# A change to a kernel

A Trainium2 kernel in raw Bass. Each change is traced through the code before it is run; then its result is given, and at the end why.

## The inputs

The reference program's inputs, by name, type and shape:

~~~text
r_dense: float32 [2048, 13]
r_sparse: int32 [2048, 26]
L0_rec_tables: float32 [26, 1250, 32]
L0_rec_lin_sparse_w: float32 [26, 1250]
L0_rec_lin_dense_w: float32 [13]
L0_rec_conv1_w: float32 [128, 676]
L0_rec_conv1_b: float32 [128]
L0_rec_conv2_w: float32 [128, 1664]
L0_rec_conv2_b: float32 [128]
L0_rec_cin_w: float32 [128, 1]
L0_rec_cin_b: float32 [1]
L0_rec_W1: float32 [845, 1024]
L0_rec_b1: float32 [1024]
L0_rec_W2: float32 [1024, 512]
L0_rec_b2: float32 [512]
L0_rec_W3: float32 [512, 256]
L0_rec_b3: float32 [256]
L0_rec_deep_w: float32 [256, 1]
L0_rec_deep_b: float32 [1]
L0_rec_bias: float32 [1]
~~~

## The kernel

This version passes the check below. Parts that the changes do not touch are left out, as marked.

~~~python
from contextlib import ExitStack
import numpy as np
import concourse.bass as bass
from concourse import mybir
F32 = mybir.dt.float32
F32R = mybir.dt.float32r
I32 = mybir.dt.int32
ALU = mybir.AluOpType
ACT = mybir.ActivationFunctionType
AX_X = mybir.AxisListType.X
P = 128
B, M, V, D, ND = 2048, 26, 1250, 32, 13
ROW = D + 1
TILES = B // P
STEP_D = 8
STEPS = D // STEP_D
Q = STEP_D // 2
COLS = STEP_D * P
CHUNK = 512
H = 64
PAIRS = M // 2
K1 = 3
NU = PAIRS + K1
F1N, F2N, F3N = 1024, 512, 256
KD = 7
DEEP_ROWS = M * ROW + ND
LAST_E = M * ROW - (KD - 1) * P
LAST_K = LAST_E + ND
GROUPS = B // CHUNK
QUARTER = P // 4
PAIR_ROWS = ((1, slice(QUARTER, 3 * QUARTER)), (0, slice(0, QUARTER)), (0, slice(3 * QUARTER, P)))
def second_of_pair(p):
    return int(QUARTER <= p < 3 * QUARTER)
ACCS = [(0, m) for m in range(F1N // P)] + [(1, m) for m in range(F2N // P)] + [(2, m) for m in range(F3N // P)]
LAYER_ROWS = (KD, F1N // P, F2N // P)
HIDDEN = (F1N + F2N) // P
assert len(ACCS) % 2 == 0
PER_GROUP = 16
ORDER = [0, 1, 2, 3, 8, 4, 5, 9, 6, 7, 10, 11, 12]
BY_PE = (3, 4, 6, 7, 9, 10)
assert sorted(ORDER) == list(range(PAIRS))
BY_DMA = tuple(n for n in range(PAIRS) if n not in BY_PE)
STEP_WORK = (
# ... lines 44 to 54 left out
LEFT = STEP_WORK[1][1]
SL_DEEP = 1
DEEP_PARTS = range(0, 3), range(3, 5), range(5, KD)
SLOTS = 3
PRO_FILLS = 6
DUMPS = 2
def step_fills(sl, ahead):
    fills = [use for kind, what in STEP_WORK if kind == "fill" for use in what]
    if ahead == 0 and sl == STEPS - 1:
        fills = [use for use in fills if not is_k(use)]
    if ahead == 0 or sl != SL_DEEP:
        fills = [use for use in fills if not is_d(use)]
    return fills
def is_k(use):
    return isinstance(use, tuple) and use[0] == "K"
def is_d(use):
    return isinstance(use, tuple) and use[0] == "D"
def is_product(use):
    return isinstance(use, int)
def group_of(n):
    return int(2 * ORDER[n] >= PER_GROUP)
assert all(group_of(BY_PE[i]) != group_of(BY_PE[i + 1]) for i in range(0, len(BY_PE), 2))
def fill_at(sl, use, ahead):
    return sum(len(step_fills(i, ahead)) for i in range(sl)) + step_fills(sl, ahead).index(use)
def before(place, ahead):
    past = [(-1, use) for use in step_fills(STEPS - 1, 1)]
    here = [(sl, use) for sl in range(STEPS) for use in step_fills(sl, ahead)]
    return (past + here)[len(past) + place - SLOTS]
TILE_FILLS = sum(len(step_fills(sl, 1)) for sl in range(STEPS))
assert TILE_FILLS % SLOTS == 0 and PRO_FILLS % SLOTS == 0
AHEAD = 6, 15, 23
assert AHEAD[-1] <= M
ROW_LOADS = 4
def feature_pairs():
    rows = [(k, p) for k in range(K1) for p in range(P)]
    pairs = {(0, h): (h, h) for h in range(M)}
    free = [r for r in rows if r not in pairs]
    for h in range(M):
        for m in range(h + 1, M):
            pairs[free.pop(0)] = (h, m)
    return pairs
def build(nc, table, sparse, dense_t, lin_dense, pair_a, pair_b, diag_a, diag_b, w2rows, conv1_b, conv2_b,
          cin_w, scalars, W1, b1, W2, b2, W3, b3, deep_w, select, low_rows, ident_f, out):
    with ExitStack() as ctx:
        def sb(name, shape, dt=F32):
            return ctx.enter_context(nc.sbuf_tensor(name, shape, dt))
        def pb(name, shape, dt=F32):
            return ctx.enter_context(nc.psum_tensor(name, shape, dt))
        def sem(name):
            return ctx.enter_context(nc.semaphore(name))
        deep_t = sb("deep_t", [P, KD, B])
# ... lines 106 to 122 left out
        IDX_N = TILES * M
        def at_start(n, first_col, pattern, **sizes):
            return sum2[:, first_col:first_col + n].rearrange(pattern, **sizes)
# ... lines 126 to 134 left out
        def sc(name, shape, dt=F32):
            return cin.enter_context(nc.sbuf_tensor(name, shape, dt))
        idx_all = sc("idx_all", [P, TILES, M], I32)
        idx_stage = sc("idx_stage", [P, M], I32)
        emb = sc("emb", [P, M, ROW])
        low_of = sc("low_of", [P, 1])
        x0_raw = [sc(f"x0_raw{i}", [P, CHUNK]) for i in range(2)]
        x0_high = sc("x0_high", [P, CHUNK], F32R)
        x0_less = sc("x0_less", [P, CHUNK])
        sel = sc("sel", [P, NU, P], F32R)
        w1s = sc("w1s", [P, K1, P])
        w2s = sc("w2s", [P, PAIRS, H])
        sq = [sc(f"sq{k}", [P, COLS]) for k in range(K1)]
        hp = [sc(f"hp{i}", [P, COLS]) for i in range(len(BY_PE))]
        xb = [sc(f"xb{i}", [P, COLS]) for i in range(len(BY_DMA))]
        x0t = [sc(f"x0t{i}", [P, CHUNK], F32R) for i in range(STEPS)]
        xk = [sc(f"xk{i}", [P, COLS]) for i in range(2)]
        r1 = sc("r1", [P, STEPS, CHUNK])
        r2 = sc("r2", [P, STEPS, CHUNK])
        cin.close()
        x_hi = sb("x_hi", [P, KD, CHUNK], F32R)
        x_lo = sb("x_lo", [P, KD, CHUNK], F32R)
# ... lines 157 to 163 left out
        bc = [pb(f"bc{i}", [P, COLS]) for i in range(SLOTS)]
        xn = pb("xn", [P, CHUNK])
        y2 = pb("y2", [P, CHUNK])
        x0_rows = nc.dram_tensor("x0_rows", (TILES, M * ROW, P), F32, kind="Internal").ap()
        idx_loaded = sem("idx_loaded")
        ident_loaded = sem("ident_loaded")
        sel_loaded = sem("sel_loaded")
        w1_loaded = sem("w1_loaded")
# ... lines 172 to 178 left out
        pads_cleared = sem("pads_cleared")
# ... lines 180 to 184 left out
        gathered = sem("gathered")
        lin_done = sem("lin_done")
        x0_loaded = [sem(f"x0_loaded{i}") for i in range(2)]
        x0_rounded = sem("x0_rounded")
        x0t_made = sem("x0t_made")
        deep_copied = sem("deep_copied")
        dumped = sem("dumped")
        spread = [sem(f"spread{i}") for i in range(len(BY_DMA))]
        filled = sem("filled")
# ... lines 194 to 200 left out
        r1_step = sem("r1_step")
        r2_step = sem("r2_step")
# ... lines 203 to 213 left out
        ALL_STEPS = TILES * STEPS
        def filled_by(t, sl, use, ahead):
            return t * TILE_FILLS + (PRO_FILLS + fill_at(sl, use, ahead) + 1)
        def slot_of(sl, use, ahead):
            return fill_at(sl, use, ahead) % SLOTS
        def squared_by(s, k):
            return s * K1 + (K1 + k + 1)
        def multiplied_by(s, n):
            return s * PAIRS + (n + 1)
        def contracted_by(s, n):
            return s * PAIRS + (n + 1)
        def k_contracted_by(s, c):
            return s * 2 + (2 + c + 1)
        def product(n):
            return hp[BY_PE.index(n)] if n in BY_PE else xb[BY_DMA.index(n)]
        GATHERED = 16 * M
        DEEP_N = len(DEEP_PARTS)
        FOLDS = 2
        SUMS = STEPS - 1 + FOLDS
        def over_tiles(eng, tile):
            tile(0, True, 2)
            with eng.Fori(1, TILES - 2) as t:
                tile(t, False, 2)
            tile(TILES - 2, False, 1)
            tile(TILES - 1, False, 0)
        N_ACC = len(ACCS)
        def over_groups(eng, group):
            group(0, True, False)
            with eng.Fori(1, GROUPS - 1) as g:
                group(g, False, False)
            group(GROUPS - 1, False, True)
        X_AFTER = {F1N // P + i: range(2 * i, min(2 * i + 2, KD)) for i in range(-(-KD // 2))}
        def x_tile(k):
            return slice(0, LAST_K if k == KD - 1 else P)
        def weights_by(g, a):
            return g * (16 * N_ACC // 2) + 16 * (a // 2 + 1)
        block = ctx.enter_context(nc.Block())
        IDENT_LOADED, SEL_LOADED, W1_LOADED, W2_LOADED, DEEP_LOADED, END_LOADED = 32, 32, 80, 48, 64, 112
        @block.sync
        def _(sp):
            sp.dma_start(raw_idx, sparse.rearrange("(t p) m -> p t m", p=P)).then_inc(idx_loaded, 16)
            sp.dma_start(idf[:, :], ident_f).then_inc(ident_loaded, 16)
            sp.dma_start(low_of[:, :], low_rows).then_inc(ident_loaded, 16)
            for i in range(2):
                half = slice(i * NU // 2, (i + 1) * NU // 2)
                sp.dma_start(hp[i][:, :].rearrange("p (u o) -> p u o", o=P), select[:, half, :]).then_inc(sel_loaded, 16)
            for dst, src in ((bias1[:, :], conv1_b.rearrange("(p o) -> p o", o=1)), (w1a, pair_a), (w1b, pair_b),
                             (da, diag_a), (db, diag_b)):
                sp.dma_start(dst, src).then_inc(w1_loaded, 16)
            sp.dma_start(w2s[:, :, :], w2rows).then_inc(w2_loaded, 16)
            for c in range(2):
                sp.dma_start(bias2[H * c:H * c + H, :], conv2_b[H:2 * H].rearrange("(p o) -> p o", o=1)).then_inc(w2_loaded, 16)
            for dst, src in ((deep_t[LAST_E:LAST_K, KD - 1, :], dense_t),
                             (bd1[:, :], b1), (bd2[:, :], b2), (bd3[:, :], b3)):
# ... lines 268 to 275 left out
            def load_weights(a):
                layer, m = ACCS[a]
                sp.dma_start(w_raw[a % 2][:, 0:LAYER_ROWS[layer], :], (W1, W2, W3)[layer][m]).then_inc(w_loaded[a % 2], 16)
            load_weights(0)
            def hold():
                sp.sem_inc(sp_held, 1)
            def dump(t):
                sp.wait_ge(deep_copied, t * DEEP_N + DEEP_N)
                hold()
                cols = bass.ds(t * P, P)
                sp.dma_start(x0_rows[bass.ds(t, 1), 0:(KD - 1) * P, :].rearrange("t (k p) b -> p (t k) b", p=P),
                             deep_t[:, 0:KD - 1, cols]).then_inc(dumped, 16)
                sp.dma_start(x0_rows[bass.ds(t, 1), (KD - 1) * P:M * ROW, :].rearrange("t p b -> p (t b)"),
                             deep_t[0:LAST_E, KD - 1, cols]).then_inc(dumped, 16)
            def await_dump(t):
                sp.wait_ge(dumped, t * (16 * DUMPS) + 16 * DUMPS)
                hold()
            def load_rows(t, sl):
                for c in range(2):
                    first = sl * STEP_D + c * Q
                    rows = x0_rows[bass.ds(t, 1), :, :].rearrange("t (m e) b -> (t m) e b", e=ROW)
                    src = rows[:, first:first + Q, :].rearrange("m d b -> m (d b)")
                    for half in range(2):
                        start = H * c + half
                        sp.dma_start(x0_raw[sl % 2][start:start + 2 * M:2, :], src).then_inc(x0_loaded[sl % 2], 16)
            def spread_by_dma(t, sl, i):
                for f, parts in PAIR_ROWS:
                    first = (2 * ORDER[BY_DMA[i]] + f) * ROW + sl * STEP_D
                    row = x0_rows[bass.ds(t, 1), first:first + STEP_D, :].rearrange("t d b -> t (d b)")
                    sp.dma_start(xb[i][parts, :], row.to_broadcast([parts.stop - parts.start, COLS])).then_inc(spread[i], 16)
            def tile(t, is_first, ahead):
                for sl in range(STEPS):
                    s = t * STEPS + sl
                    for i, n in enumerate(BY_DMA):
                        if not (is_first and sl == 0):
                            sp.wait_ge(contracted, contracted_by(s - 1, n))
                            hold()
                        spread_by_dma(t, sl, i)
                    if sl == SL_DEEP + 1 and ahead > 0:
                        await_dump(t + 1)
                    if sl < 2 or ahead > 0:
                        sp.wait_ge(x0t_made, s + 1)
                        hold()
                        load_rows(t + (sl + 2) // STEPS, (sl + 2) % STEPS)
                    if sl == SL_DEEP and ahead > 0:
                        dump(t + 1)
            dump(0)
            await_dump(0)
            sp.wait_ge(pads_cleared, 2)
            for sl in range(2):
                load_rows(0, sl)
            over_tiles(sp, tile)
            sp.wait_ge(contracted, ALL_STEPS * PAIRS)
            load_weights(1)
            def deep_group(g, is_first, is_last):
                for a in range(N_ACC):
                    if not (is_last and a + 2 >= N_ACC):
                        sp.wait_ge(w_low, g * N_ACC + (a + 1))
                        hold()
                        load_weights((a + 2) % N_ACC)
            over_groups(sp, deep_group)
            sp.wait_ge(row_ready, GROUPS)
            sp.dma_start(out.rearrange("(g n) -> g n", n=CHUNK),
                         orow[0:32 * (GROUPS - 1) + 1:32, :]).then_inc(stored, 16)
            sp.wait_ge(stored, 16)
        @block.gpsimd
        def _(pool):
            nc.gpsimd.iota(field_base, [[0, TILES], [V, M]], base=0, channel_multiplier=0).then_inc(iota_done, 1)
            for x in x0_raw:
                nc.gpsimd.memset(x[:, :], 0.0).then_inc(pads_cleared, 1)
            def hold():
                pool.sem_inc(pool_held, 1)
            def stage(t):
                hold()
                nc.gpsimd.tensor_copy(idx_stage[:, :], idx_all[:, bass.ds(t, 1), :].rearrange("p a m -> p (a m)")).then_inc(idx_staged, 1)
                pool.wait_ge(idx_staged, t + 1)
                hold()
            def gather(fields):
                for m in fields:
                    nc.gpsimd.indirect_dma_start(
                        out=emb[:, m, :], out_offset=None, in_=table,
                        in_offset=bass.IndirectOffsetOnAxis(ap=idx_stage[:, m:m + 1], axis=0)).then_inc(gathered, 16)
            def make_x0t(s, sl):
                pool.wait_ge(x0_rounded, s + 1)
                nc.gpsimd.tensor_tensor(x0t[sl][:, :], x0_high[:, :], x0_less[:, :], ALU.add).then_inc(x0t_made, 1)
            def add_up(t, sl, r, step, read, each, out_sum):
                s = t * STEPS + sl
                pool.wait_ge(read, s * each + each)
                if sl > 1:
                    pool.wait_ge(step, t * SUMS + (sl - 1))
                nc.gpsimd.tensor_tensor(r[:, 0, :], r[:, 0, :], r[:, sl, :], ALU.add).then_inc(step, 1)
                if sl == STEPS - 1:
                    pool.wait_ge(step, t * SUMS + (STEPS - 1))
                    nc.gpsimd.tensor_tensor(r[:, 0, 0:2 * P], r[:, 0, 0:2 * P], r[:, 0, 2 * P:4 * P], ALU.add).then_inc(step, 1)
                    pool.wait_ge(step, t * SUMS + STEPS)
                    nc.gpsimd.tensor_tensor(out_sum[:, bass.ds(t * P, P)], r[:, 0, 0:P], r[:, 0, P:2 * P], ALU.add).then_inc(step, 1)
            pool.wait_ge(idx_step, 4)
            stage(0)
            gather(range(M))
            def free_emb(t, dense_turned):
                pool.wait_ge(filled, dense_turned)
                pool.wait_ge(lin_done, t + 1)
                stage(t + 1)
            for sl in range(2):
                make_x0t(sl, sl)
            free_emb(0, DEEP_N)
            gather(range(AHEAD[2]))
            def tile(t, is_first, ahead):
                def next_x0t(sl):
                    s = t * STEPS + sl
                    if sl >= 2:
                        pool.wait_ge(filled, filled_by(t, sl - 2, BY_PE[-1], ahead))
                    elif not is_first:
                        pool.wait_ge(filled, filled_by(t - 1, sl + 2, BY_PE[-1], 1))
                    if sl < 2 or ahead > 0:
                        make_x0t(s + 2, (sl + 2) % STEPS)
                if ahead > 0:
                    gather(range(AHEAD[2], M))
                if not is_first:
                    add_up(t - 1, STEPS - 1, r2, r2_step, y2_read, 1, sum2)
                next_x0t(0)
                add_up(t, 1, r1, r1_step, xn_read, 2, sum1)
                next_x0t(1)
                if ahead > 1:
                    free_emb(t + 1, filled_by(t, SL_DEEP, ("D", DEEP_N - 1), ahead))
                    gather(range(AHEAD[0]))
                add_up(t, 2, r1, r1_step, xn_read, 2, sum1)
                add_up(t, 1, r2, r2_step, y2_read, 1, sum2)
                next_x0t(2)
                if ahead > 1:
                    gather(range(AHEAD[0], AHEAD[1]))
                add_up(t, 3, r1, r1_step, xn_read, 2, sum1)
                next_x0t(3)
                add_up(t, 2, r2, r2_step, y2_read, 1, sum2)
                if ahead > 1:
                    gather(range(AHEAD[1], AHEAD[2]))
# ... lines 412 to 414 left out
        def _(dve):
            dve.wait_ge(idx_loaded, 16)
            nc.vector.tensor_scalar(wrapped, raw_idx, 0.0, float(V), ALU.is_lt, ALU.mult).then_inc(idx_step, 1)
            dve.wait_ge(idx_step, 1)
            nc.vector.tensor_tensor(wrapped, wrapped, raw_idx, ALU.add).then_inc(idx_step, 1)
# ... lines 420 to 433 left out
            dve.wait_ge(w1_step, 5)
            nc.vector.tensor_scalar(w1s[0:M, 0, :], w1s[0:M, 0, :], 4.0, None, ALU.mult).then_inc(w1_step, 1)
            dve.wait_ge(w1_step, 6)
            nc.vector.tensor_tensor(w1s[0:M, 0, :], w1s[0:M, 0, :], diag, ALU.add).then_inc(w1_step, 1)
            dve.wait_ge(end_loaded, END_LOADED)
            nc.vector.tensor_reduce(bias_out[:, :], sc3[:, :], AX_X, ALU.add).then_inc(bias_summed, 1)
            def sum_linear(t):
                dve.wait_ge(gathered, t * GATHERED + GATHERED)
                nc.vector.tensor_reduce(lin_sum[:, bass.ds(t, 1)], emb[:, 0:M, D], AX_X, ALU.add).then_inc(lin_done, 1)
            sum_linear(0)
            def tile(t, is_first, ahead):
                for sl in range(STEPS):
                    s = t * STEPS + sl
                    start = is_first and sl == 0
                    for n in range(PAIRS):
                        if n == 0:
                            dve.wait_ge(xk_made, s * 2 + 2)
                        if n in BY_PE:
                            dve.wait_ge(filled, filled_by(t, sl, n, ahead))
                            if not start:
                                dve.wait_ge(contracted, contracted_by(s - 1, n))
                            x = bc[slot_of(sl, n, ahead)]
                        else:
                            i = BY_DMA.index(n)
                            dve.wait_ge(spread[i], s * (16 * len(PAIR_ROWS)) + 16 * len(PAIR_ROWS))
                            x = xb[i]
                        nc.vector.tensor_tensor(product(n)[:, :], x[:, :], xk[sl % 2][:, :], ALU.mult).then_inc(multiplied, 1)
                        if n == 3 and sl == SL_DEEP and ahead > 0:
                            sum_linear(t + 1)
            over_tiles(dve, tile)
            def lower_x(g, k):
                dve.wait_ge(x_high, g * KD + (k + 1))
                rows = x_tile(k)
                nc.vector.tensor_tensor(x_lo[rows, k, :], deep_t[rows, k, bass.ds(g * CHUNK, CHUNK)], x_hi[rows, k, :],
                                        ALU.subtract).then_inc(x_low, 1)
            def lower_w(g, a):
                dve.wait_ge(w_high, g * N_ACC + (a + 1))
                ks = slice(0, LAYER_ROWS[ACCS[a % N_ACC][0]])
                nc.vector.tensor_tensor(w_lo[a % 2][:, ks, :], w_raw[a % 2][:, ks, :], w_hi[a % 2][:, ks, :],
                                        ALU.subtract).then_inc(w_low, 1)
# ... lines 474 to 490 left out
        def _(pe):
            def turn_deep(slot, ks):
                rows = emb[:, :, :].rearrange("p m e -> p (m e)")
                for at, k in enumerate(ks):
                    n = min(P, M * ROW - k * P)
                    last = nc.tensor.transpose(bc[slot][0:n, at * P:(at + 1) * P], rows[:, k * P:k * P + n], idf[:, :])
                last.then_inc(filled, 1)
            def spread_pair(n, slot, x):
                for c in range(2):
                    first = H * c + (H // 2) * group_of(n)
                    rows = slice(first, first + H // 2)
                    last = nc.tensor.matmul(bc[slot][:, c * CHUNK:(c + 1) * CHUNK], sel[rows, ORDER[n], :], x[rows, :],
                                            start=True, stop=True)
                last.then_inc(filled, 1)
            def spread_sum(k, slot, x):
                for c in range(2):
                    rows = slice(H * c, H * c + H)
                    last = nc.tensor.matmul(bc[slot][:, c * CHUNK:(c + 1) * CHUNK], sel[rows, PAIRS + k, :], x[rows, :],
                                            start=True, stop=True)
                last.then_inc(filled, 1)
            def contract_k(c):
                cols = slice(c * CHUNK, (c + 1) * CHUNK)
                for k in range(K1):
                    last = nc.tensor.matmul(xn[:, :], w1s[:, k, :], sq[k][:, cols], start=(k == 0), stop=(k == K1 - 1))
                last.then_inc(k_contracted, 1)
# ... lines 516 to 521 left out
            def slot_free(t, sl, use, is_first, ahead):
# ... lines 523 to 528 left out
                if is_product(held):
                    pe.wait_ge(multiplied, multiplied_by(s, held))
                elif is_k(held):
                    pe.wait_ge(squared, squared_by(s, held[1]))
                else:
                    pe.wait_ge(deep_copied, t * DEEP_N + (DEEP_N + held[1] + 1))
            def fill(t, sl, use, ahead):
                slot = slot_of(sl, use, ahead)
                s = t * STEPS + sl
                if is_product(use):
                    spread_pair(use, slot, x0t[sl])
                elif is_k(use):
                    if use[1] == 0:
                        pe.wait_ge(x0t_made, s + 2)
                    spread_sum(use[1], slot, x0t[(sl + 1) % STEPS])
                else:
                    if use[1] == 0:
                        pe.wait_ge(gathered, t * GATHERED + 2 * GATHERED)
                    turn_deep(slot, DEEP_PARTS[use[1]])
            pe.wait_ge(ident_loaded, IDENT_LOADED)
            pe.wait_ge(gathered, GATHERED)
            for i, ks in enumerate(DEEP_PARTS):
                turn_deep(i, ks)
            pe.wait_ge(sel_rounded, 2)
            pe.wait_ge(x0t_made, 1)
            for k in range(K1):
                pe.wait_ge(deep_copied, k + 1)
                spread_sum(k, k, x0t[0])
            pe.wait_ge(w1_step, 7)
            pe.wait_ge(squared, K1)
            contract_k(0)
            pe.wait_ge(xn_read, 1)
            contract_k(1)
            pe.wait_ge(w2_loaded, W2_LOADED)
            pe.wait_ge(deep_loaded, DEEP_LOADED)
            def tile(t, is_first, ahead):
                for sl in range(STEPS):
                    s = t * STEPS + sl
                    start = is_first and sl == 0
                    final = ahead == 0 and sl == STEPS - 1
                    there = step_fills(sl, ahead)
                    for kind, what in STEP_WORK:
                        if kind == "fill":
                            uses = [use for use in what if use in there]
                            for use in uses:
                                if is_product(use):
                                    slot_free(t, sl, use, is_first, ahead)
                            for use in uses:
                                if not is_product(use):
                                    slot_free(t, sl, use, is_first, ahead)
                                fill(t, sl, use, ahead)
                        elif kind == "of_last" and not start:
                            for n in what:
                                pe.wait_ge(multiplied, multiplied_by(s - 1, n))
                                contract(n)
                        elif kind == "of_this":
                            if what[0] == 0 and not start:
                                pe.wait_ge(y2_read, s)
                            for n in what:
                                pe.wait_ge(multiplied, multiplied_by(s, n))
                                contract(n)
                        elif kind == "first" and not final:
                            if what == 0:
                                pe.wait_ge(squared, squared_by(s, K1 - 1))
                            pe.wait_ge(xn_read, s * 2 + (2 + what))
                            contract_k(what)
                    if final:
                        for n in LEFT:
                            pe.wait_ge(multiplied, multiplied_by(s, n))
                            contract(n)
# ... lines 599 to 643 left out
        def _(act):
            act.wait_ge(sel_loaded, SEL_LOADED)
            for i in range(2):
                half = slice(i * NU // 2, (i + 1) * NU // 2)
                nc.scalar.activation(sel[:, half, :], hp[i][:, :].rearrange("p (u o) -> p u o", o=P), ACT.Copy).then_inc(sel_rounded, 1)
            act.wait_ge(w1_loaded, W1_LOADED)
            nc.scalar.activation(xk[0][:, 0:1], bias1[:, :], ACT.Sigmoid)
            def round_x0(t, sl, is_first=False):
                s = t * STEPS + sl
                act.wait_ge(x0_loaded[sl % 2], (t * (STEPS // 2) + (sl // 2 + 1)) * (16 * ROW_LOADS))
                if not is_first:
                    act.wait_ge(x0t_made, s)
                nc.scalar.activation(x0_high[:, :], x0_raw[sl % 2][:, :], ACT.Copy)
                nc.scalar.activation(x0_less[:, :], x0_raw[sl % 2][:, :], ACT.Copy, scale=low_of[:, :]).then_inc(x0_rounded, 1)
            def copy_deep(slot, t, ks, at):
                cols = bass.ds(t * P, P)
                src = bc[slot][:, at * P:(at + len(ks)) * P].rearrange("p (k b) -> p k b", b=P)
                return nc.scalar.activation(deep_t[:, ks[0]:ks[-1] + 1, cols], src, ACT.Copy)
            def copy_deep_last(slot, t, at):
                cols = bass.ds(t * P, P)
                nc.scalar.activation(deep_t[0:LAST_E, KD - 1, cols], bc[slot][0:LAST_E, at * P:(at + 1) * P],
                                     ACT.Copy).then_inc(deep_copied, 1)
            def turned_deep(slot, t, part):
                ks = DEEP_PARTS[part]
                if part < DEEP_N - 1:
                    copy_deep(slot, t, ks, 0).then_inc(deep_copied, 1)
                else:
                    copy_deep(slot, t, ks[:-1], 0)
                    copy_deep_last(slot, t, len(ks) - 1)
            def square(k, slot):
                nc.scalar.activation(sq[k][:, :], bc[slot][:, :], ACT.Square).then_inc(squared, 1)
            def read_xn(slot, sl, c):
                cols = slice(c * CHUNK, (c + 1) * CHUNK)
                nc.scalar.activation(xk[slot][0:H, cols], xn[0:H, :], ACT.Sigmoid, bias=bias1[0:H, :])
                nc.scalar.activation(xk[slot][H:P, cols], xn[0:H, :], ACT.Sigmoid, bias=bias1[0:H, :]).then_inc(xk_made, 1)
                nc.scalar.activation(r1[H * c:H * c + H, sl, :], xn[H:P, :], ACT.Sigmoid, bias=bias1[H:P, :]).then_inc(xn_read, 1)
            def read_y2(s, sl):
                act.wait_ge(contracted, s * PAIRS + PAIRS)
                nc.scalar.activation(r2[:, sl, :], y2[:, :], ACT.Sigmoid, bias=bias2[:, :]).then_inc(y2_read, 1)
            act.wait_ge(ident_loaded, IDENT_LOADED)
            act.wait_ge(w1_step, 7)
            for i in range(DEEP_N):
                act.wait_ge(filled, i + 1)
                turned_deep(i, 0, i)
            round_x0(0, 0, True)
            round_x0(0, 1)
            for k in range(K1):
                act.wait_ge(filled, 3 + k + 1)
                square(k, k)
            for c in range(2):
                act.wait_ge(k_contracted, c + 1)
                read_xn(0, 0, c)
            act.wait_ge(w2_loaded, W2_LOADED)
            def tile(t, is_first, ahead):
                for sl in range(STEPS):
                    s = t * STEPS + sl
                    start = is_first and sl == 0
                    there = step_fills(sl, ahead)
                    for kind, what in STEP_WORK:
                        if kind == "fill":
                            for use in what:
                                if is_k(use) and use in there:
                                    act.wait_ge(filled, filled_by(t, sl, use, ahead))
                                    act.wait_ge(k_contracted, k_contracted_by(s - 1, 1))
                                    square(use[1], slot_of(sl, use, ahead))
                                if is_d(use) and use in there:
                                    act.wait_ge(filled, filled_by(t, sl, use, ahead))
                                    turned_deep(slot_of(sl, use, ahead), t + 1, use[1])
                        elif kind == "of_last" and not start:
                            if sl == 1 and not is_first:
                                act.wait_ge(r2_step, t * SUMS)
                            read_y2(s - 1, (sl - 1) % STEPS)
                        elif kind == "first" and ("K", 0) in there:
                            act.wait_ge(k_contracted, k_contracted_by(s, what))
                            if what == 0:
                                act.wait_ge(multiplied, s * PAIRS + 1)
                                if sl == STEPS - 1:
                                    act.wait_ge(r1_step, (t + 1) * SUMS)
                            read_xn((sl + 1) % 2, (sl + 1) % STEPS, what)
                            if what == 0 and (sl < 2 or ahead > 0):
                                round_x0(t + (sl + 2) // STEPS, (sl + 2) % STEPS)
            over_tiles(act, tile)
            def upper_x(g, k):
                rows = x_tile(k)
                nc.scalar.activation(x_hi[rows, k, :], deep_t[rows, k, bass.ds(g * CHUNK, CHUNK)],
                                     ACT.Copy).then_inc(x_high, 1)
            def upper_w(g, a):
                act.wait_ge(w_loaded[a % 2], weights_by(g, a))
                ks = slice(0, LAYER_ROWS[ACCS[a % N_ACC][0]])
                nc.scalar.activation(w_hi[a % 2][:, ks, :], w_raw[a % 2][:, ks, :], ACT.Copy).then_inc(w_high, 1)
# ... lines 734 to 767 left out
def kernel(r_dense, r_sparse, L0_rec_tables, L0_rec_lin_sparse_w, L0_rec_lin_dense_w, L0_rec_conv1_w,
# ... lines 769 to 779 left out
    select = np.zeros((2, 2, PER_GROUP, 2, NU, P), np.float32)
    for (k, p), (h, m) in feature_pairs().items():
        row_a[p, k] = h * M + m
        if m != h:
            row_b[p, k] = m * M + h
        for field in (h, m):
            select[:, field // PER_GROUP, field % PER_GROUP, :, PAIRS + k, p] = (1, -1)
    for j in range(PAIRS):
        for p in range(P):
            field = 2 * j + second_of_pair(p)
            select[:, field // PER_GROUP, field % PER_GROUP, :, j, p] = (1, -1)
    by_field = conv1.reshape(P, M, M)
    by_pair = f(L0_rec_conv2_w)[H:].reshape(H, H, PAIRS, 2)
    w2 = np.stack([by_pair[:, p % H, :, second_of_pair(p)].T for p in range(P)])
# ... lines 794 to 796 left out
    def by_tile(w):
        return w.reshape(-1, P, w.shape[1] // P, P).transpose(2, 1, 0, 3)
    ins = {
# ... lines 800 to 804 left out
        "scalars": np.tile(np.concatenate([f(L0_rec_cin_b), f(L0_rec_deep_b), f(L0_rec_bias)]), (P, 1)),
        "W1": by_tile(deep1), "b1": f(L0_rec_b1).reshape(-1, P).T, "W2": by_tile(f(L0_rec_W2)), "b2": f(L0_rec_b2).reshape(-1, P).T, "W3": by_tile(f(L0_rec_W3)),
        "b3": f(L0_rec_b3).reshape(-1, P).T, "deep_w": f(L0_rec_deep_w).reshape(-1, P).T,
        "select": select.reshape(P, NU, P), "low_rows": np.tile(np.float32([[0], [-1]]), (P // 2, 1)),
        "ident_f": np.eye(P, dtype=np.float32),
    }
    nc = _bacc.Bacc("TRN2", target_bir_lowering=False, num_devices=1)
    arrays, args = {}, []
    for name, a in ins.items():
        a = np.ascontiguousarray(a)
        arrays[name] = a
        args.append(nc.dram_tensor(name, a.shape, _mybir.dt.from_np(a.dtype), kind="ExternalInput").ap())
    args.append(nc.dram_tensor("result", (B,), _mybir.dt.float32, kind="ExternalOutput").ap())
# ... lines 818 to 821 left out
~~~

## The check

Each version is built for the chip and then run in the instruction-level simulator with its race detector on. The run must end, and the outputs must be finite and agree with the reference within bounds. A version can fail by a data race, a semaphore race, a deadlock, NaN or inf, wrong values, a read of memory that it has not written, or a refusal by the build. The simulator fills memory that was never written with NaN and refuses most reads of bytes that still belong to an earlier tile.

## Change 1, to the kernel above

~~~diff
--- before.py
+++ after.py
@@ -82,7 +82,7 @@
     return (past + here)[len(past) + place - SLOTS]
 TILE_FILLS = sum(len(step_fills(sl, 1)) for sl in range(STEPS))
 assert TILE_FILLS % SLOTS == 0 and PRO_FILLS % SLOTS == 0
-AHEAD = 6, 15, 23
+AHEAD = 8, 16, 23
 assert AHEAD[-1] <= M
 ROW_LOADS = 4
 def feature_pairs():
@@ -94,7 +94,7 @@
             pairs[free.pop(0)] = (h, m)
     return pairs
 def build(nc, table, sparse, dense_t, lin_dense, pair_a, pair_b, diag_a, diag_b, w2rows, conv1_b, conv2_b,
-          cin_w, scalars, W1, b1, W2, b2, W3, b3, deep_w, select, low_rows, ident_f, out):
+          cin_w, scalars, W1, b1, W2, b2, W3, b3, deep_w, select, ident_f, out):
     with ExitStack() as ctx:
         def sb(name, shape, dt=F32):
             return ctx.enter_context(nc.sbuf_tensor(name, shape, dt))
@@ -137,10 +137,7 @@
         idx_all = sc("idx_all", [P, TILES, M], I32)
         idx_stage = sc("idx_stage", [P, M], I32)
         emb = sc("emb", [P, M, ROW])
-        low_of = sc("low_of", [P, 1])
-        x0_raw = [sc(f"x0_raw{i}", [P, CHUNK]) for i in range(2)]
-        x0_high = sc("x0_high", [P, CHUNK], F32R)
-        x0_less = sc("x0_less", [P, CHUNK])
+        deep_halves = sc("deep_halves", [P, 2, KD, P], F32R)
         sel = sc("sel", [P, NU, P], F32R)
         w1s = sc("w1s", [P, K1, P])
         w2s = sc("w2s", [P, PAIRS, H])
@@ -149,8 +146,8 @@
         xb = [sc(f"xb{i}", [P, COLS]) for i in range(len(BY_DMA))]
         x0t = [sc(f"x0t{i}", [P, CHUNK], F32R) for i in range(STEPS)]
         xk = [sc(f"xk{i}", [P, COLS]) for i in range(2)]
-        r1 = sc("r1", [P, STEPS, CHUNK])
-        r2 = sc("r2", [P, STEPS, CHUNK])
+        r1 = sc("r1", [P, STEPS + 1, CHUNK])
+        r2 = sc("r2", [P, STEPS + 1, CHUNK])
         cin.close()
         x_hi = sb("x_hi", [P, KD, CHUNK], F32R)
         x_lo = sb("x_lo", [P, KD, CHUNK], F32R)
@@ -165,6 +162,7 @@
         xn = pb("xn", [P, CHUNK])
         y2 = pb("y2", [P, CHUNK])
         x0_rows = nc.dram_tensor("x0_rows", (TILES, M * ROW, P), F32, kind="Internal").ap()
+        x0_halves = nc.dram_tensor("x0_halves", (TILES, 2, M * ROW, P), F32, kind="Internal").ap()
         idx_loaded = sem("idx_loaded")
         ident_loaded = sem("ident_loaded")
         sel_loaded = sem("sel_loaded")
@@ -185,8 +183,9 @@
         gathered = sem("gathered")
         lin_done = sem("lin_done")
         x0_loaded = [sem(f"x0_loaded{i}") for i in range(2)]
-        x0_rounded = sem("x0_rounded")
-        x0t_made = sem("x0t_made")
+        deep_rounded = sem("deep_rounded")
+        deep_lowered = sem("deep_lowered")
+        halves_dumped = sem("halves_dumped")
         deep_copied = sem("deep_copied")
         dumped = sem("dumped")
         spread = [sem(f"spread{i}") for i in range(len(BY_DMA))]
@@ -248,12 +247,11 @@
         def weights_by(g, a):
             return g * (16 * N_ACC // 2) + 16 * (a // 2 + 1)
         block = ctx.enter_context(nc.Block())
-        IDENT_LOADED, SEL_LOADED, W1_LOADED, W2_LOADED, DEEP_LOADED, END_LOADED = 32, 32, 80, 48, 64, 112
+        IDENT_LOADED, SEL_LOADED, W1_LOADED, W2_LOADED, DEEP_LOADED, END_LOADED = 16, 32, 80, 48, 64, 112
         @block.sync
         def _(sp):
             sp.dma_start(raw_idx, sparse.rearrange("(t p) m -> p t m", p=P)).then_inc(idx_loaded, 16)
             sp.dma_start(idf[:, :], ident_f).then_inc(ident_loaded, 16)
-            sp.dma_start(low_of[:, :], low_rows).then_inc(ident_loaded, 16)
             for i in range(2):
                 half = slice(i * NU // 2, (i + 1) * NU // 2)
                 sp.dma_start(hp[i][:, :].rearrange("p (u o) -> p u o", o=P), select[:, half, :]).then_inc(sel_loaded, 16)
@@ -290,14 +288,25 @@
             def await_dump(t):
                 sp.wait_ge(dumped, t * (16 * DUMPS) + 16 * DUMPS)
                 hold()
+            def dump_halves(t):
+                sp.wait_ge(deep_lowered, t * 2 + 2)
+                hold()
+                for i in range(2):
+                    sp.dma_start(x0_halves[bass.ds(t, 1), i, 0:(KD - 1) * P, :].rearrange("t (k p) b -> p (t k) b", p=P),
+                                 deep_halves[:, i, 0:KD - 1, :].bitcast(F32)).then_inc(halves_dumped, 16)
+                    sp.dma_start(x0_halves[bass.ds(t, 1), i, (KD - 1) * P:M * ROW, :].rearrange("t p b -> p (t b)"),
+                                 deep_halves[0:LAST_E, i, KD - 1, :].bitcast(F32)).then_inc(halves_dumped, 16)
+            def await_halves(t):
+                sp.wait_ge(halves_dumped, t * (32 * DUMPS) + 32 * DUMPS)
+                hold()
             def load_rows(t, sl):
-                for c in range(2):
-                    first = sl * STEP_D + c * Q
-                    rows = x0_rows[bass.ds(t, 1), :, :].rearrange("t (m e) b -> (t m) e b", e=ROW)
-                    src = rows[:, first:first + Q, :].rearrange("m d b -> m (d b)")
-                    for half in range(2):
+                for half in range(2):
+                    rows = x0_halves[bass.ds(t, 1), half, :, :].rearrange("t (m e) b -> (t m) e b", e=ROW)
+                    for c in range(2):
+                        first = sl * STEP_D + c * Q
                         start = H * c + half
-                        sp.dma_start(x0_raw[sl % 2][start:start + 2 * M:2, :], src).then_inc(x0_loaded[sl % 2], 16)
+                        sp.dma_start(x0t[sl][start:start + 2 * M:2, :].bitcast(F32),
+                                     rows[:, first:first + Q, :].rearrange("m d b -> m (d b)")).then_inc(x0_loaded[sl % 2], 16)
             def spread_by_dma(t, sl, i):
                 for f, parts in PAIR_ROWS:
                     first = (2 * ORDER[BY_DMA[i]] + f) * ROW + sl * STEP_D
@@ -311,19 +320,25 @@
                             sp.wait_ge(contracted, contracted_by(s - 1, n))
                             hold()
                         spread_by_dma(t, sl, i)
-                    if sl == SL_DEEP + 1 and ahead > 0:
-                        await_dump(t + 1)
-                    if sl < 2 or ahead > 0:
-                        sp.wait_ge(x0t_made, s + 1)
-                        hold()
-                        load_rows(t + (sl + 2) // STEPS, (sl + 2) % STEPS)
+                        if i == 2 and sl == SL_DEEP + 1 and ahead > 0:
+                            dump_halves(t + 1)
+                        if i == 3 and sl == SL_DEEP + 1 and ahead > 0:
+                            await_halves(t + 1)
+                        if i == 3 and (sl < 2 or ahead > 0):
+                            if is_first and sl == 0:
+                                sp.wait_ge(filled, PRO_FILLS)
+                            load_rows(t + (sl + 2) // STEPS, (sl + 2) % STEPS)
                     if sl == SL_DEEP and ahead > 0:
                         dump(t + 1)
+                if ahead > 0:
+                    await_dump(t + 1)
+            dump_halves(0)
             dump(0)
-            await_dump(0)
-            sp.wait_ge(pads_cleared, 2)
+            sp.wait_ge(pads_cleared, STEPS)
+            await_halves(0)
             for sl in range(2):
                 load_rows(0, sl)
+            await_dump(0)
             over_tiles(sp, tile)
             sp.wait_ge(contracted, ALL_STEPS * PAIRS)
             load_weights(1)
@@ -341,8 +356,8 @@
         @block.gpsimd
         def _(pool):
             nc.gpsimd.iota(field_base, [[0, TILES], [V, M]], base=0, channel_multiplier=0).then_inc(iota_done, 1)
-            for x in x0_raw:
-                nc.gpsimd.memset(x[:, :], 0.0).then_inc(pads_cleared, 1)
+            for x in x0t:
+                nc.gpsimd.memset(x[:, :].bitcast(F32), 0.0).then_inc(pads_cleared, 1)
             def hold():
                 pool.sem_inc(pool_held, 1)
             def stage(t):
@@ -355,20 +370,18 @@
                     nc.gpsimd.indirect_dma_start(
                         out=emb[:, m, :], out_offset=None, in_=table,
                         in_offset=bass.IndirectOffsetOnAxis(ap=idx_stage[:, m:m + 1], axis=0)).then_inc(gathered, 16)
-            def make_x0t(s, sl):
-                pool.wait_ge(x0_rounded, s + 1)
-                nc.gpsimd.tensor_tensor(x0t[sl][:, :], x0_high[:, :], x0_less[:, :], ALU.add).then_inc(x0t_made, 1)
             def add_up(t, sl, r, step, read, each, out_sum):
                 s = t * STEPS + sl
+                total = r[:, STEPS, :]
                 pool.wait_ge(read, s * each + each)
                 if sl > 1:
                     pool.wait_ge(step, t * SUMS + (sl - 1))
-                nc.gpsimd.tensor_tensor(r[:, 0, :], r[:, 0, :], r[:, sl, :], ALU.add).then_inc(step, 1)
+                nc.gpsimd.tensor_tensor(total, r[:, 0, :] if sl == 1 else total, r[:, sl, :], ALU.add).then_inc(step, 1)
                 if sl == STEPS - 1:
                     pool.wait_ge(step, t * SUMS + (STEPS - 1))
-                    nc.gpsimd.tensor_tensor(r[:, 0, 0:2 * P], r[:, 0, 0:2 * P], r[:, 0, 2 * P:4 * P], ALU.add).then_inc(step, 1)
+                    nc.gpsimd.tensor_tensor(total[:, 0:2 * P], total[:, 0:2 * P], total[:, 2 * P:4 * P], ALU.add).then_inc(step, 1)
                     pool.wait_ge(step, t * SUMS + STEPS)
-                    nc.gpsimd.tensor_tensor(out_sum[:, bass.ds(t * P, P)], r[:, 0, 0:P], r[:, 0, P:2 * P], ALU.add).then_inc(step, 1)
+                    nc.gpsimd.tensor_tensor(out_sum[:, bass.ds(t * P, P)], total[:, 0:P], total[:, P:2 * P], ALU.add).then_inc(step, 1)
             pool.wait_ge(idx_step, 4)
             stage(0)
             gather(range(M))
@@ -376,36 +389,22 @@
                 pool.wait_ge(filled, dense_turned)
                 pool.wait_ge(lin_done, t + 1)
                 stage(t + 1)
-            for sl in range(2):
-                make_x0t(sl, sl)
             free_emb(0, DEEP_N)
             gather(range(AHEAD[2]))
             def tile(t, is_first, ahead):
-                def next_x0t(sl):
-                    s = t * STEPS + sl
-                    if sl >= 2:
-                        pool.wait_ge(filled, filled_by(t, sl - 2, BY_PE[-1], ahead))
-                    elif not is_first:
-                        pool.wait_ge(filled, filled_by(t - 1, sl + 2, BY_PE[-1], 1))
-                    if sl < 2 or ahead > 0:
-                        make_x0t(s + 2, (sl + 2) % STEPS)
                 if ahead > 0:
                     gather(range(AHEAD[2], M))
                 if not is_first:
                     add_up(t - 1, STEPS - 1, r2, r2_step, y2_read, 1, sum2)
-                next_x0t(0)
                 add_up(t, 1, r1, r1_step, xn_read, 2, sum1)
-                next_x0t(1)
                 if ahead > 1:
                     free_emb(t + 1, filled_by(t, SL_DEEP, ("D", DEEP_N - 1), ahead))
                     gather(range(AHEAD[0]))
                 add_up(t, 2, r1, r1_step, xn_read, 2, sum1)
                 add_up(t, 1, r2, r2_step, y2_read, 1, sum2)
-                next_x0t(2)
                 if ahead > 1:
                     gather(range(AHEAD[0], AHEAD[1]))
                 add_up(t, 3, r1, r1_step, xn_read, 2, sum1)
-                next_x0t(3)
                 add_up(t, 2, r2, r2_step, y2_read, 1, sum2)
                 if ahead > 1:
                     gather(range(AHEAD[1], AHEAD[2]))
@@ -441,6 +440,12 @@
                 dve.wait_ge(gathered, t * GATHERED + GATHERED)
                 nc.vector.tensor_reduce(lin_sum[:, bass.ds(t, 1)], emb[:, 0:M, D], AX_X, ALU.add).then_inc(lin_done, 1)
             sum_linear(0)
+            def lower_deep(t):
+                dve.wait_ge(deep_rounded, t * DEEP_N + DEEP_N)
+                for rows, ks in ((slice(0, P), slice(0, KD - 1)), (slice(0, LAST_E), slice(KD - 1, KD))):
+                    nc.vector.tensor_tensor(deep_halves[rows, 1, ks, :], deep_t[rows, ks, bass.ds(t * P, P)],
+                                            deep_halves[rows, 0, ks, :], ALU.subtract).then_inc(deep_lowered, 1)
+            lower_deep(0)
             def tile(t, is_first, ahead):
                 for sl in range(STEPS):
                     s = t * STEPS + sl
@@ -460,6 +465,9 @@
                         nc.vector.tensor_tensor(product(n)[:, :], x[:, :], xk[sl % 2][:, :], ALU.mult).then_inc(multiplied, 1)
                         if n == 3 and sl == SL_DEEP and ahead > 0:
                             sum_linear(t + 1)
+                        if n == 7 and sl == SL_DEEP and ahead > 0:
+                            dve.wait_ge(halves_dumped, t * (32 * DUMPS) + 32 * DUMPS)
+                            lower_deep(t + 1)
             over_tiles(dve, tile)
             def lower_x(g, k):
                 dve.wait_ge(x_high, g * KD + (k + 1))
@@ -531,7 +539,7 @@
                 elif is_k(held):
                     pe.wait_ge(squared, squared_by(s, held[1]))
                 else:
-                    pe.wait_ge(deep_copied, t * DEEP_N + (DEEP_N + held[1] + 1))
+                    pe.wait_ge(deep_rounded, t * DEEP_N + (DEEP_N + held[1] + 1))
             def fill(t, sl, use, ahead):
                 slot = slot_of(sl, use, ahead)
                 s = t * STEPS + sl
@@ -539,7 +547,7 @@
                     spread_pair(use, slot, x0t[sl])
                 elif is_k(use):
                     if use[1] == 0:
-                        pe.wait_ge(x0t_made, s + 2)
+                        pe.wait_ge(x0_loaded[(sl + 1) % 2], (t * (STEPS // 2) + ((sl + 1) // 2 + 1)) * (16 * ROW_LOADS))
                     spread_sum(use[1], slot, x0t[(sl + 1) % STEPS])
                 else:
                     if use[1] == 0:
@@ -550,9 +558,9 @@
             for i, ks in enumerate(DEEP_PARTS):
                 turn_deep(i, ks)
             pe.wait_ge(sel_rounded, 2)
-            pe.wait_ge(x0t_made, 1)
+            pe.wait_ge(x0_loaded[0], 16 * ROW_LOADS)
             for k in range(K1):
-                pe.wait_ge(deep_copied, k + 1)
+                pe.wait_ge(deep_rounded, k + 1)
                 spread_sum(k, k, x0t[0])
             pe.wait_ge(w1_step, 7)
             pe.wait_ge(squared, K1)
@@ -648,28 +656,23 @@
                 nc.scalar.activation(sel[:, half, :], hp[i][:, :].rearrange("p (u o) -> p u o", o=P), ACT.Copy).then_inc(sel_rounded, 1)
             act.wait_ge(w1_loaded, W1_LOADED)
             nc.scalar.activation(xk[0][:, 0:1], bias1[:, :], ACT.Sigmoid)
-            def round_x0(t, sl, is_first=False):
-                s = t * STEPS + sl
-                act.wait_ge(x0_loaded[sl % 2], (t * (STEPS // 2) + (sl // 2 + 1)) * (16 * ROW_LOADS))
-                if not is_first:
-                    act.wait_ge(x0t_made, s)
-                nc.scalar.activation(x0_high[:, :], x0_raw[sl % 2][:, :], ACT.Copy)
-                nc.scalar.activation(x0_less[:, :], x0_raw[sl % 2][:, :], ACT.Copy, scale=low_of[:, :]).then_inc(x0_rounded, 1)
-            def copy_deep(slot, t, ks, at):
+            def turned_deep(slot, t, part, is_first=False):
+                ks = DEEP_PARTS[part]
                 cols = bass.ds(t * P, P)
-                src = bc[slot][:, at * P:(at + len(ks)) * P].rearrange("p (k b) -> p k b", b=P)
-                return nc.scalar.activation(deep_t[:, ks[0]:ks[-1] + 1, cols], src, ACT.Copy)
-            def copy_deep_last(slot, t, at):
-                cols = bass.ds(t * P, P)
-                nc.scalar.activation(deep_t[0:LAST_E, KD - 1, cols], bc[slot][0:LAST_E, at * P:(at + 1) * P],
-                                     ACT.Copy).then_inc(deep_copied, 1)
-            def turned_deep(slot, t, part):
-                ks = DEEP_PARTS[part]
-                if part < DEEP_N - 1:
-                    copy_deep(slot, t, ks, 0).then_inc(deep_copied, 1)
-                else:
-                    copy_deep(slot, t, ks[:-1], 0)
-                    copy_deep_last(slot, t, len(ks) - 1)
+                whole = len(ks) if ks[-1] < KD - 1 else len(ks) - 1
+                pieces = [(slice(0, P), ks[0], ks[0] + whole, 0)]
+                if whole < len(ks):
+                    pieces.append((slice(0, LAST_E), KD - 1, KD, whole * P))
+                for rows, k, k_end, at in pieces:
+                    src = bc[slot][rows, at:at + (k_end - k) * P].rearrange("p (k b) -> p k b", b=P)
+                    last = nc.scalar.activation(deep_t[rows, k:k_end, cols], src, ACT.Copy)
+                last.then_inc(deep_copied, 1)
+                if part == 0 and not is_first:
+                    act.wait_ge(halves_dumped, t * (32 * DUMPS))
+                for rows, k, k_end, at in pieces:
+                    src = bc[slot][rows, at:at + (k_end - k) * P].rearrange("p (k b) -> p k b", b=P)
+                    last = nc.scalar.activation(deep_halves[rows, 0, k:k_end, :], src, ACT.Copy)
+                last.then_inc(deep_rounded, 1)
             def square(k, slot):
                 nc.scalar.activation(sq[k][:, :], bc[slot][:, :], ACT.Square).then_inc(squared, 1)
             def read_xn(slot, sl, c):
@@ -684,9 +687,7 @@
             act.wait_ge(w1_step, 7)
             for i in range(DEEP_N):
                 act.wait_ge(filled, i + 1)
-                turned_deep(i, 0, i)
-            round_x0(0, 0, True)
-            round_x0(0, 1)
+                turned_deep(i, 0, i, True)
             for k in range(K1):
                 act.wait_ge(filled, 3 + k + 1)
                 square(k, k)
@@ -711,17 +712,19 @@
                                     turned_deep(slot_of(sl, use, ahead), t + 1, use[1])
                         elif kind == "of_last" and not start:
                             if sl == 1 and not is_first:
-                                act.wait_ge(r2_step, t * SUMS)
+                                act.wait_ge(r2_step, t * SUMS - (SUMS - 1))
+                            if sl == STEPS - 1 and not is_first:
+                                act.wait_ge(r2_step, t * SUMS - (SUMS - (STEPS - 1)))
                             read_y2(s - 1, (sl - 1) % STEPS)
                         elif kind == "first" and ("K", 0) in there:
                             act.wait_ge(k_contracted, k_contracted_by(s, what))
                             if what == 0:
                                 act.wait_ge(multiplied, s * PAIRS + 1)
                                 if sl == STEPS - 1:
-                                    act.wait_ge(r1_step, (t + 1) * SUMS)
+                                    act.wait_ge(r1_step, t * SUMS + 1)
+                                if sl == 1 and not is_first:
+                                    act.wait_ge(r1_step, t * SUMS - (SUMS - (STEPS - 1)))
                             read_xn((sl + 1) % 2, (sl + 1) % STEPS, what)
-                            if what == 0 and (sl < 2 or ahead > 0):
-                                round_x0(t + (sl + 2) // STEPS, (sl + 2) % STEPS)
             over_tiles(act, tile)
             def upper_x(g, k):
                 rows = x_tile(k)
@@ -783,11 +786,11 @@
         if m != h:
             row_b[p, k] = m * M + h
         for field in (h, m):
-            select[:, field // PER_GROUP, field % PER_GROUP, :, PAIRS + k, p] = (1, -1)
+            select[:, field // PER_GROUP, field % PER_GROUP, :, PAIRS + k, p] = 1
     for j in range(PAIRS):
         for p in range(P):
             field = 2 * j + second_of_pair(p)
-            select[:, field // PER_GROUP, field % PER_GROUP, :, j, p] = (1, -1)
+            select[:, field // PER_GROUP, field % PER_GROUP, :, j, p] = 1
     by_field = conv1.reshape(P, M, M)
     by_pair = f(L0_rec_conv2_w)[H:].reshape(H, H, PAIRS, 2)
     w2 = np.stack([by_pair[:, p % H, :, second_of_pair(p)].T for p in range(P)])
@@ -805,8 +808,7 @@
         "scalars": np.tile(np.concatenate([f(L0_rec_cin_b), f(L0_rec_deep_b), f(L0_rec_bias)]), (P, 1)),
         "W1": by_tile(deep1), "b1": f(L0_rec_b1).reshape(-1, P).T, "W2": by_tile(f(L0_rec_W2)), "b2": f(L0_rec_b2).reshape(-1, P).T, "W3": by_tile(f(L0_rec_W3)),
         "b3": f(L0_rec_b3).reshape(-1, P).T, "deep_w": f(L0_rec_deep_w).reshape(-1, P).T,
-        "select": select.reshape(P, NU, P), "low_rows": np.tile(np.float32([[0], [-1]]), (P // 2, 1)),
-        "ident_f": np.eye(P, dtype=np.float32),
+        "select": select.reshape(P, NU, P), "ident_f": np.eye(P, dtype=np.float32),
     }
     nc = _bacc.Bacc("TRN2", target_bir_lowering=False, num_devices=1)
     arrays, args = {}, []
~~~

### Trace

1. Hunks in order.
 - `AHEAD` becomes 8, 16, 23.
 - `low_rows`/`low_of` leave; `IDENT_LOADED` becomes 16.
 - `x0_raw`, `x0_high`, `x0_less` leave; `deep_halves` [P,2,7,P] F32R arrives; `r1`, `r2` gain a fifth plane.
 - DRAM `x0_halves` arrives; `x0_rounded`, `x0t_made` give way to `deep_rounded`, `deep_lowered`, `halves_dumped`.
 - SP gets `dump_halves`, `await_halves`; `load_rows` fills `x0t` directly; waits and loads move inside the spread loop, and `await_dump` to the tile's end.
 - Pool clears `x0t`, loses `make_x0t`, and adds up into plane `STEPS`.
 - DVE gets `lower_deep`.
 - PE waits on `deep_rounded` and `x0_loaded`.
 - ACT loses `round_x0` and writes `deep_halves`; its `r1_step`/`r2_step` waits change.
 - `select` holds 1 in both halves.

2. Space. The removed tensors take 4096 + 2048 + 2048 + 4 = 8196 bytes a partition; the added ones take 7168 + 4096 = 11264. Growth is 3068 bytes. The printed tensors, with `sum1`/`sum2` at 8192 each, come to about 201.5 thousand bytes against about 212.9 thousand usable. Lines 106 to 122 and 126 to 134 are left out, so the total cannot be formed.

3. Arithmetic. `x0t` row `H*c + 2*m + half` receives field m's high or low half. `select[..., :, j, p] = 1` now sums high and low, where the old rows held x and x minus high in effect. ACT writes the high half as F32R; DVE computes `deep_t` minus high into the low half, as `lower_x` does for the deep layers. Fields 26 to 31 have zero select rows, and rows 52 to 63 of each half of `x0t` are zeroed by Pool; `sp.wait_ge(pads_cleared, STEPS)` is 4 for four memsets. No NaN pad remains.

4. Who writes `x0_halves` before it is read? `DUMPS` is 2, so each tile raises `halves_dumped` by 4 × 16 = 64, matching `32 * DUMPS`. Tile 0: `await_halves(0)` waits for 64 before `load_rows(0, 0)`. Tile t, sl 2: at i = 2 comes `dump_halves(t + 1)`, at i = 3 `await_halves(t + 1)`, then `load_rows(t + 1, 0)`. Every full count is awaited, as the Trainium skill asks of a DMA that reads another's output. Rows 0:768 plus the last 90 cover 858 = M*ROW. `await_dump(t + 1)` at the tile's end still precedes the first spread of tile t+1.

5. Are the halves overwritten while a dump reads them? ACT `turned_deep(…, t + 1, 0)` waits `halves_dumped` ≥ (t+1)·64, which is tile t's dump. DVE waits `t * 64 + 64`, the same value. Parts 1 and 2 follow part 0 on ACT. `lower_deep` waits `deep_rounded` 3(t+1)+3; the `deep_t` copy is an earlier ACT instruction on the same FIFO, so the later increment covers it, as `copy_deep` before `copy_deep_last` already needed. PE's `slot_free` now waits `deep_rounded`, after both ACT reads of the slot. Rows 90 and up of the last piece are neither written nor read.

6. Is `x0t` overwritten early? Step s loads `x0t[(s+2)%4]`, last read by the pair fills of step s−2. `BY_DMA` is 0, 1, 2, 5, 8, 11, 12, so i = 3 means n = 5, and SP has waited `contracted_by(s - 1, 5)`. That contraction needs `multiplied(s-1, 5)`, and DVE's n = 3 and 4 of step s−1 needed PE fills issued after all those of s−2. At s = 0 and 1 the targets `x0t[2]` and `x0t[3]` are only zeroed beforehand. No race.

7. Can two loads count together on one `x0_loaded`? Step s+2 shares the semaphore with step s. PE's wait for step s stands in the K fill of step s−1, at 64·(its ordinal). At s = 0 `sp.wait_ge(filled, PRO_FILLS)` puts step 2's load behind the prologue wait of 64. At s = 1 the load of step 3 goes behind `contracted_by(0, 5)`, and PE must have passed its K wait of step 0 by then. This holds if K fills precede the contraction of n = 5 on PE, or if that contraction is in `LEFT`. `STEP_WORK` is left out, so the point stays open; no printed line contradicts it.

8. Could DVE deadlock at n = 7 of `SL_DEEP`? It waits for all three D parts, hence PE's `("D", 2)` fill and ACT's reads. A cycle needs a D slot or an earlier PE item in that step to wait for a product above 7. The order is again in `STEP_WORK`. SP is not in the cycle: spreads up to n = 5 of sl 1 precede its sl 2 wait on `deep_lowered`, and the spreads of sl 1 depend only on the previous step. Pool's gathers for t+1 finish at the tile's start. Open, with no printed cycle.

9. Sums: `SUMS` is 5. ACT writes r1 plane 0 at sl 3 after `r1_step` ≥ 5t+1, the add that read planes 0 and 1. Plane 1 at the next sl 0 follows from the same wait. Plane 2 at sl 1 waits 5t−2 = 5(t−1)+3, which covers planes 2 and 3. For r2, plane 0 at sl 1 waits 5t−4 = 5(t−1)+1, and plane 1 at sl 2 is covered too. Plane 2 at sl 3 waits 5(t−1)+3, which covers plane 3 at the next sl 0. Pool does those adds early in tile t, before anything that needs ACT's later work. No cycle.

10. Does `add_up(t, 1, r1…)` overwrite `total` while the last add of t−1 reads it? ACT no longer supplies the order. Pool issues r1's final add, then r2's sl 2 add; in tile t the r2 sl 3 add waits `r2_step` 5(t−1)+2, raised by that later add. The queue is FIFO and each core keeps its own partitions, so r1's final add is over. For r2, `add_up(t, 2, r1…)` waits for `add_up(t, 1, r1…)`, issued after r2's final add. Closed, by these intervening waits.

11. Removed waits. ACT's and SP's `x0t_made` waits guarded only removed buffers or loads now ordered by step 6. Pool's `filled` waits guarded only `x0t`. `stage` still follows `lin_done`, which implies every gather landed, so `AHEAD` changes timing alone. The `gathered` totals stay 416 a tile.

12. Operand legality. SP issues the DMAs with `.bitcast(F32)` on the F32R side, and `x0_halves` is F32, so no cast happens on HWDGE. `lower_deep` starts both inputs on partition 0. Pool touches SBUF only. F32R matmul operands now arrive by an F32 DMA and an F32 memset; the values are already rounded or zero. The Trainium skill does not say whether a builder demands a rounding producer.

13. Weighing. No printed line yields a certain fault. The open points are the space total of step 2, the PE order behind steps 7 and 8 and the builder's view of step 12. The riskiest new access is the direct load into `x0t`, closed for data by `sp.wait_ge(contracted, contracted_by(s - 1, n))` at n = 5. The forecast is a pass, with moderate confidence.

Verdict before the run: it passes the check (chance of passing: 68 in 100).

### Result

The version passed the check.

## Why change 1 passed

A near version failed with a semaphore race:

~~~text
SemaphoreRace: SP (I-111) increments semaphore 120:x0_loaded0 from 64 to 80 and is not ordered after PE (I-2927)'s wait for it >= 64, which can be met by SP (I-89) (incremented it to 16), SP (I-90) (incremented it to 32), SP (I-91) (incremented it to 48), SP (I-92) (incremented it to 64) and also by SP (I-90) (incremented it to 32), SP (I-91) (incremented it to 48), SP (I-92) (incremented it to 64) and this update: on hardware the wait may pass after either.
~~~

From that version to this one:

~~~diff
--- before.py
+++ after.py
@@ -326,4 +326,6 @@
                             await_halves(t + 1)
                         if i == 3 and (sl < 2 or ahead > 0):
+                            if is_first and sl == 0:
+                                sp.wait_ge(filled, PRO_FILLS)
                             load_rows(t + (sl + 2) // STEPS, (sl + 2) % STEPS)
                     if sl == SL_DEEP and ahead > 0:
~~~

The easiest place to break is `x0_loaded`, because `load_rows` for steps 0 and 2 raises the same semaphore, four loads of 16 each. PE's prologue wait `pe.wait_ge(x0_loaded[0], 16 * ROW_LOADS)` asks for 64, meant as all of step 0's loads.

At `is_first and sl == 0`, SP skips its `contracted` wait, so without `sp.wait_ge(filled, PRO_FILLS)` nothing holds step 2's loads behind PE's wait. The near version's message names I-111 taking the count from 64 to 80, likely step 2's first load. It says the wait can be met by I-89 to I-92, or by I-90, I-91, I-92 and I-111. In the second case one of step 0's loads may not have landed.

The rule comes from the message: an increment that a wait does not count, but that can also meet it, must be ordered after the wait or after the increments that the wait counts. The Trainium skill's DMA page gives the hardware reason: two DMAs in flight on one semaphore can fill the count early.

The added line closes it. `PRO_FILLS` is 6: three `turn_deep` fills, then three `spread_sum` fills issued after the wait on `x0_loaded[0]`. `filled` at 6 therefore proves that wait passed. PE needs no `spread` before that point, so the line adds no cycle there. Before the change, SP's `sp.wait_ge(x0t_made, s + 1)` held the corresponding load back.

The trace in hindsight. The forecast was right. Step 7 decided it: it quotes `sp.wait_ge(filled, PRO_FILLS)` and places step 2's load behind the prologue wait of 64, which is the near version's fault.

Step 3 is false in "the old rows held x and x minus high in effect": they held high, and high minus x, which `(1, -1)` combined. Step 9 is false in "Pool does those adds early in tile t": r1's count 5(t-1)+3 and r2's count 5(t-1)+1 are raised in tile t-1. Step 11 is false in "guarded only removed buffers or loads now ordered by step 6": SP's `x0t_made` wait also kept step s+2's increments of `x0_loaded` behind the wait for step s, and for step 2's load it is the `filled` wait of step 7, not step 6, that replaces it.

Steps 7 and 8 left the order in `STEP_WORK` open, and step 2 the space total, on left-out lines. The run settles these for the simulator and the build, along with step 12's doubt about a rounding producer.

To carry over. When DMA loads of successive steps share one semaphore and an intermediate buffer's handshake is removed, check, first trip included, that each later load is issued only after the consumer's wait for the earlier count has passed, or after all the increments which that wait counts.
